# A change to a kernel

A Trainium2 kernel in raw Bass for eight cores. Each change is traced through the code before it is run; then its result is given, and at the end why.

## The inputs

From the reference program:

~~~python
kernel_name = 'mk_seq_preln_d1_jaxref_1024_64b1ea'
def setup_inputs(seed: int = 0):
    np.random.seed(seed)
    _w = jnp.asarray
    def _L0_attn_setup():
        import jax, jax.numpy as jnp
        import numpy as np
        N_IN = 1024
        KSIZE = 31
        PAD_L = 30
        HEADS = 16
        key = jax.random.key(seed)
        k1, k2 = jax.random.split(key)
        B, T, C = (2, 2048, N_IN)
        x = jax.random.normal(k1, (B, T, C), dtype=jnp.float32)
        w_lin = jax.random.normal(k2, (HEADS * KSIZE, C), dtype=jnp.float32) * (1.0 / np.sqrt(C))
        return {'x': x, 'w_lin': w_lin}
    _L0_attn_in = _L0_attn_setup()
    def _L0_ffn_setup():
        import jax, jax.numpy as jnp
        import numpy as np
        THRESH_FACTOR = 0.7
        def ternary_quantize(w):
            delta = THRESH_FACTOR * jnp.mean(jnp.abs(w))
            return jnp.where(w > delta, 1.0, jnp.where(w < -delta, -1.0, 0.0)).astype(w.dtype)
        key = jax.random.key(seed)
        k1, k2, k3 = jax.random.split(key, 3)
        B, S, D_IN, D_OUT = (8, 4096, 1024, 1024)
        inp = {'input': jax.random.normal(k1, (B, S, D_IN), dtype=jnp.float32), 'weight': jax.random.normal(k2, (D_OUT, D_IN), dtype=jnp.float32) * (1.0 / np.sqrt(D_IN)), 'alpha': jnp.ones((1,), dtype=jnp.float32), 'bias': jax.random.normal(k3, (D_OUT,), dtype=jnp.float32) * (1.0 / np.sqrt(D_IN))}
        return inp
    _L0_ffn_in = _L0_ffn_setup()
    _d = {
        "L0_attn_x": _L0_attn_in["x"],
        "L0_attn_w_lin": _L0_attn_in["w_lin"],
        "L0_ffn_weight": _L0_ffn_in["weight"],
        "L0_ffn_alpha": _L0_ffn_in["alpha"],
        "L0_ffn_bias": _L0_ffn_in["bias"],
    }
    _x0 = _d["L0_attn_x"]
    _d["L0_attn_x"] = jax.random.normal(jax.random.fold_in(jax.random.key(seed), 1), (4, 4096, 1024), dtype=_x0.dtype)
    del _x0
    return _d
~~~

## The kernel

This version passes the check below.

~~~python
import contextlib
import numpy as np
import concourse.bass as bass
import concourse.mybir as mybir
from concourse.bass_utils import run_bass_kernel_spmd
F32 = mybir.dt.float32
BF16 = mybir.dt.bfloat16
ALU = mybir.AluOpType
ACT = mybir.ActivationFunctionType
AX = mybir.AxisListType
NCORES = 8
T = 2048
C = 1024
H = 16
K = 31
R = 64
F = H * K
NT = T // 128
NC8 = C // 128
EPS = 1e-5
BROW = 128 * H
BWIN = 64 * H
SROW = BWIN + H
BOFF = 2 * H
NSTG = 2
LT = 1
LN = 2
LS = 3
LB = 3
LX = LB + 1
LA = LX + 1
LF = 7
NI = NT + LF
NX1 = 7
NBN = 3
NXT2 = LF - LX
NSM = 4
EPITCH = H
def build_nc():
    nc = bass.Bass("TRN2", target_bir_lowering=False)
    x_d = nc.dram_tensor("x", [T, C], F32, kind="ExternalInput")
    halo_d = nc.dram_tensor("halo", [32, C], F32, kind="ExternalInput")
    wl_d = nc.dram_tensor("wl", [128, NC8 * F], F32, kind="ExternalInput")
    wt_d = nc.dram_tensor("wt", [128, NC8 * C], F32, kind="ExternalInput")
    bias_d = nc.dram_tensor("bias", [1, C], F32, kind="ExternalInput")
    alpha_d = nc.dram_tensor("alpha", [1, 1], F32, kind="ExternalInput")
    out_d = nc.dram_tensor("out", [T, C], F32, kind="ExternalOutput")
    stage_d = nc.dram_tensor("stage", [NSTG * 128 * SROW + BOFF], BF16, kind="Internal")
    al = nc.alloc_sbuf_tensor
    xs = al("xs", [128, NT * C], F32)
    wtern_at = (nc.sbuf_base + 31) // 32 * 32
    wtern = al("wtern", [128, NC8 * C], BF16)
    wlf = nc.alloc_sbuf_tensor_at("wlf", [128, NC8 * F], F32, offset=wtern_at)
    wlb = al("wlb", [128, NC8 * F], BF16)
    biasb = al("biasb", [128, C], F32)
    xh = al("xh", [64, C], F32)
    ident = al("ident", [128, 128], BF16)
    xn = al("xn", [128, NX1 * C], BF16)
    xhs = al("xhs", [128, NX1 * C], BF16)
    xnT = al("xnT", [128, 2 * C], BF16)
    lg = al("lg", [128, 2 * F], F32)
    ex = al("ex", [128, 2 * K * EPITCH], F32)
    wn = al("wn", [128, 2 * F], BF16)
    zero = al("zero", [128, SROW - F], BF16)
    wtf = al("wtf", [128, NC8 * C], F32)
    bn_at = (nc.sbuf_base + 31) // 32 * 32
    bn = al("bn", [128, NBN * BROW], BF16)
    bnz = nc.alloc_sbuf_tensor_at("bnz", [128, NBN * BROW // 2], F32, offset=bn_at)
    bts = al("bts", [128, 2 * BROW], BF16)
    xn2 = al("xn2", [128, 2 * C], BF16)
    xn2T = al("xn2T", [128, NXT2 * C], BF16)
    onesf = al("onesf", [128, 128], F32)
    alphab = al("alphab", [128, 1], F32)
    nalpha = al("nalpha", [128, 1], F32)
    mhalf = al("mhalf", [128, 1], F32)
    st1 = al("st1", [128, (NT + 1) * 12], F32)
    st2 = al("st2", [128, NT * 12], F32)
    mv1 = al("mv1", [128, (NT + 1) * 2], F32)
    mv2 = al("mv2", [128, NT * 2], F32)
    ve1 = al("ve1", [128, NT + 1], F32)
    rs1 = al("rs1", [128, NT + 1], F32)
    nm1 = al("nm1", [128, NT + 1], F32)
    ve2 = al("ve2", [128, NT], F32)
    rp2 = al("rp2", [128, NT], F32)
    rs2 = al("rs2", [128, NT], F32)
    nm2 = al("nm2", [128, NT], F32)
    mx = al("mx", [128, NSM * H], F32)
    sums = al("sums", [128, NSM * H], F32)
    recs = al("recs", [128, NSM * H], F32)
    absp = al("absp", [128, 16], F32)
    dlt = al("dlt", [128, 2], F32)
    ps_t1 = nc.alloc_psum_tensor("ps_t1", [128, C], BF16)
    ps_t2 = nc.alloc_psum_tensor("ps_t2", [128, C], BF16)
    ps_wp = nc.alloc_psum_tensor("ps_wp", [128, 512], F32)
    ps_bt = nc.alloc_psum_tensor("ps_bt", [128, 1024], BF16)
    ps_pa = nc.alloc_psum_tensor("ps_pa", [128, C], F32)
    ps_ff = [nc.alloc_psum_tensor(f"ps_ff{i}", [128, 512], F32) for i in range(2)]
    stack = contextlib.ExitStack()
    def sem(name):
        return stack.enter_context(nc.semaphore(name))
    s_x = [sem(f"xl{i}") for i in range(NT)]
    s_halo = sem("halo")
    s_wl = [sem(f"wl{i}") for i in range(4)]
    s_wt = [sem(f"wt{i}") for i in range(4)]
    s_ba_ld = sem("bald")
    s_al_ld = sem("alld")
    s_prep = sem("prep")
    s_st = sem("st")
    s_mv1 = sem("mv1")
    s_ln1 = sem("ln1")
    s_n1h = sem("n1h")
    s_n1 = sem("n1")
    s_cast = sem("cast")
    s_casta = sem("casta")
    s_hs = [sem(f"hs{i}") for i in range(NX1)]
    s_t1 = sem("t1")
    s_te1 = sem("te1")
    s_wp = sem("wp")
    s_mx = sem("mx")
    s_sub = sem("sub")
    s_ex = sem("ex")
    s_sum = sem("sum")
    s_rec = sem("rec")
    s_mu = sem("mu")
    s_sw = [sem(f"sw{i}") for i in range(4)]
    s_rd = [sem(f"rd{i}") for i in range(NBN)]
    s_bt = sem("bt")
    s_ge = sem("ge")
    s_ag = sem("ag")
    s_x1 = sem("x1")
    s_st2 = sem("st2")
    s_mv2 = sem("mv2")
    s_ln2 = sem("ln2")
    s_n2 = sem("n2")
    s_ba = sem("ba")
    s_t2 = sem("t2")
    s_te2 = sem("te2")
    s_ff = sem("ff")
    s_out = sem("out")
    s_od = [sem(f"od{i}") for i in range(4)]
    s_absa = sem("absa")
    s_absv = sem("absv")
    s_abst = sem("abst")
    s_tot = sem("tot")
    s_dlt = sem("dlt")
    s_sg = sem("sg")
    s_tern = sem("tern")
    s_zd = sem("zd")
    s_zb = sem("zb")
    block = stack.enter_context(nc.Block())
    def xs_t(i, lo=0, n=C):
        return xs[:, i * C + lo:i * C + lo + n]
    def slot(t, i, n, size):
        s = i % n
        return t[:, s * size:(s + 1) * size]
    def hs_count(i):
        s, use = i % NX1, i // NX1
        return 32 * (use + 1) - (16 if s == 0 else 0)
    @block.sync
    def _(sync):
        sync.dma_start(xh[32:64, :], halo_d[:]).then_inc(s_halo, 16)
        def load_x(i):
            sync.dma_start(xs_t(i), x_d[i * 128:(i + 1) * 128, :]).then_inc(s_x[i], 16)
        load_x(0)
        load_x(1)
        for q in range(4):
            sync.dma_start(wlf[:, 2 * q * F:2 * (q + 1) * F],
                           wl_d[:, 2 * q * F:2 * (q + 1) * F]).then_inc(s_wl[q], 16)
        sync.dma_start(alphab[:], bass.AP(alpha_d, 0, [[0, 128], [1, 1]])).then_inc(s_al_ld, 16)
        load_x(2)
        def half_shift(i):
            sync.wait_ge(s_n1, i + 1)
            if i >= NX1:
                sync.wait_ge(s_ag, i - NX1 + 1)
            sync.dma_start(xhs[64:128, (i % NX1) * C:(i % NX1 + 1) * C],
                           xn[0:64, (i % NX1) * C:(i % NX1 + 1) * C]).then_inc(s_hs[i % NX1], 16)
            if i + 1 < NT:
                j = (i + 1) % NX1
                if i + 1 >= NX1:
                    sync.wait_ge(s_ag, i + 1 - NX1 + 1)
                sync.dma_start(xhs[0:64, j * C:(j + 1) * C],
                               xn[64:128, (i % NX1) * C:(i % NX1 + 1) * C]).then_inc(s_hs[j], 16)
        def stage_write(i):
            sync.wait_ge(s_mu, i + 1)
            if i == 0:
                sync.wait_ge(s_zd, 32)
            if i >= NSTG:
                j = i - NSTG
                sync.wait_ge(s_rd[j % NBN], 64 * (j // NBN + 1))
            sync.dma_start(bass.AP(stage_d, (i % NSTG) * 128 * SROW + BOFF, [[SROW, 128], [1, F]]),
                           wn[:, (i % 2) * F:(i % 2 + 1) * F]).then_inc(s_sw[i % 4], 16)
        def stage_read(i):
            sync.wait_ge(s_sw[i % 4], 16 * (i // 4 + 1))
            if i == 0:
                sync.wait_ge(s_zb, 2)
            if i >= NBN:
                sync.wait_ge(s_bt, 2 * (i - NBN) + 2)
            for j in range(4):
                at = (i % NBN) * BROW + 32 * (j % 2 + 1) * H
                sync.dma_start(bn[32 * j:32 * j + 32, at:at + BWIN],
                               bass.AP(stage_d, ((i % NSTG) * 128 + 32 * j) * SROW,
                                       [[BWIN, 32], [1, BWIN]])).then_inc(s_rd[i % NBN], 16)
        def store(i):
            sync.wait_ge(s_out, 2 * i + 2)
            sync.dma_start(out_d[i * 128:(i + 1) * 128, :], xs_t(i)).then_inc(s_od[i % 4], 16)
        sync.wait_ge(s_zb, 1)
        sync.dma_start(bass.AP(stage_d, BOFF + F, [[NSTG * SROW, 128], [SROW, NSTG], [1, SROW - F]]),
                       bass.AP(zero, 0, [[SROW - F, 128], [0, NSTG], [1, SROW - F]])).then_inc(s_zd, 16)
        sync.dma_start(bass.AP(stage_d, 0, [[BOFF, 1], [1, BOFF]]), zero[0:1, 0:BOFF]).then_inc(s_zd, 16)
        half_shift(0)
        half_shift(1)
        for n in range(NI):
            if n <= LF:
                if n + LN < NT:
                    half_shift(n + LN)
                if 0 <= n - 1 < NT:
                    stage_write(n - 1)
                if 0 <= n - 2 < NT:
                    stage_read(n - 2)
            else:
                if 0 <= n - 2 < NT:
                    stage_read(n - 2)
                if n + LN < NT:
                    half_shift(n + LN)
                if 0 <= n - 1 < NT:
                    stage_write(n - 1)
            if n >= 3 and n + 5 < NT:
                load_x(n + 5)
            if n == 4:
                sync.dma_start(biasb[:], bass.AP(bias_d, 0, [[0, 128], [1, C]])).then_inc(s_ba_ld, 16)
            if 0 <= n - LF < NT:
                store(n - LF)
        for q in range(4):
            sync.wait_ge(s_od[q], 16 * (NT // 4))
    @block.gpsimd
    def _(gpsimd):
        gpsimd.memset(zero[:], 0.0)
        gpsimd.drain().then_inc(s_zb, 1)
        gpsimd.memset(ident[:], 1.0)
        gpsimd.memset(mhalf[:], -0.5)
        gpsimd.memset(onesf[:], 1.0)
        gpsimd.drain()
        gpsimd.affine_select(ident[:], ident[:], [[-1, 128]], ALU.is_equal, 0.0, base=0,
                             channel_multiplier=1)
        gpsimd.memset(xhs[0:32, 0:C], 0.0)
        gpsimd.drain().then_inc(s_prep, 1)
        def ln1(k):
            p = slice(32, 64) if k == 0 else slice(0, 128)
            gpsimd.wait_ge(s_mv1, k + 1)
            gpsimd.tensor_scalar(ve1[p, k:k + 1], mv1[p, 2 * k + 1:2 * k + 2], EPS, None, ALU.add)
            gpsimd.drain()
            gpsimd.tensor_tensor(rs1[p, k:k + 1], ve1[p, k:k + 1], mhalf[p, :], ALU.pow)
            gpsimd.drain()
            gpsimd.tensor_scalar(nm1[p, k:k + 1], mv1[p, 2 * k:2 * k + 1], rs1[p, k:k + 1], -1.0,
                                 ALU.mult, ALU.mult).then_inc(s_ln1, 1)
        def ln2(i):
            gpsimd.wait_ge(s_mv2, i + 1)
            gpsimd.tensor_scalar(ve2[:, i:i + 1], mv2[:, 2 * i + 1:2 * i + 2], EPS, None, ALU.add)
            gpsimd.drain()
            gpsimd.tensor_tensor(rp2[:, i:i + 1], ve2[:, i:i + 1], mhalf[:], ALU.pow)
            gpsimd.drain()
            gpsimd.tensor_scalar(rs2[:, i:i + 1], rp2[:, i:i + 1], alphab[:, 0:1], None, ALU.mult)
            gpsimd.tensor_scalar(nm2[:, i:i + 1], mv2[:, 2 * i:2 * i + 1], rp2[:, i:i + 1],
                                 nalpha[:, 0:1], ALU.mult, ALU.mult).then_inc(s_ln2, 1)
        def weights_mul(i):
            gpsimd.wait_ge(s_rec, i + 1)
            if i >= 2:
                gpsimd.wait_ge(s_sw[(i - 2) % 4], 16 * ((i - 2) // 4 + 1))
            o, e = (i % 2) * F, (i % 2) * K * EPITCH
            gpsimd.tensor_tensor(
                bass.AP(wn, o, [[2 * F, 128], [H, K], [1, H]]),
                bass.AP(ex, e, [[2 * K * EPITCH, 128], [EPITCH, K], [1, H]]),
                bass.AP(recs, (i % NSM) * H, [[NSM * H, 128], [0, K], [1, H]]),
                ALU.mult).then_inc(s_mu, 1)
        def bias_add(i):
            gpsimd.wait_ge(s_n2, i + 1)
            if i == 0:
                gpsimd.wait_ge(s_ba_ld, 16)
            gpsimd.tensor_tensor(xs_t(i), xs_t(i), biasb[:], ALU.add).then_inc(s_ba, 1)
        ln1(0)
        gpsimd.drain()
        ln1(1)
        ln1(2)
        gpsimd.memset(bnz[:], 0.0)
        gpsimd.drain().then_inc(s_zb, 1)
        gpsimd.wait_ge(s_al_ld, 16)
        gpsimd.tensor_scalar(nalpha[:], alphab[:], -1.0, None, ALU.mult)
        gpsimd.drain()
        ln1(3)
        for n in range(NI):
            if 0 <= n - LA < NT:
                bias_add(n - LA)
            if 0 <= n - LX < NT:
                ln2(n - LX)
            if 0 <= n - 1 < NT:
                weights_mul(n - 1)
            if n + LS < NT:
                ln1(n + LS + 1)
        gpsimd.wait_ge(s_out, 2 * NT)
    @block.vector
    def _(vector):
        def stats1_in(k):
            if k == 0:
                return slice(32, 64), xh[32:64, 0:512], xh[32:64, 512:C]
            return slice(0, 128), xs_t(k - 1, 0, 512), xs_t(k - 1, 512, 512)
        def stats1_a(k):
            if k == 0:
                vector.wait_ge(s_halo, 16)
            else:
                vector.wait_ge(s_x[k - 1], 16)
            p, a, _ = stats1_in(k)
            vector.bn_stats(st1[p, 12 * k:12 * k + 6], a)
        def stats1_b(k):
            p, _, b = stats1_in(k)
            vector.bn_stats(st1[p, 12 * k + 6:12 * k + 12], b).then_inc(s_st, 1)
        def aggr1(k):
            p = stats1_in(k)[0]
            vector.wait_ge(s_st, k + 1)
            vector.bn_aggr(mv1[p, 2 * k:2 * k + 2], st1[p, 12 * k:12 * k + 12]).then_inc(s_mv1, 1)
        def residual(i):
            vector.wait_ge(s_ag, i + 1)
            vector.tensor_tensor(xs_t(i), ps_pa[:], xs_t(i), ALU.add).then_inc(s_x1, 1)
        def stats2(i):
            vector.wait_ge(s_x1, i + 1)
            vector.bn_stats(st2[:, 12 * i:12 * i + 6], xs_t(i, 0, 512))
            vector.bn_stats(st2[:, 12 * i + 6:12 * i + 12], xs_t(i, 512, 512)).then_inc(s_st2, 1)
        def aggr2(i):
            vector.wait_ge(s_st2, i + 1)
            vector.bn_aggr(mv2[:, 2 * i:2 * i + 2], st2[:, 12 * i:12 * i + 12]).then_inc(s_mv2, 1)
        def row_max(i):
            vector.wait_ge(s_wp, i + 1)
            vector.tensor_reduce(mx[:, (i % NSM) * H:(i % NSM + 1) * H].unsqueeze(2),
                                 bass.AP(ps_wp, 0, [[512, 128], [1, H], [H, K]]), AX.X, ALU.max,
                                 opt_input=False, opt_output=False).then_inc(s_mx, 1)
        def less_max(i):
            vector.wait_ge(s_mx, i + 1)
            if i >= 2:
                vector.wait_ge(s_ex, i - 1)
            vector.tensor_tensor(bass.AP(lg, (i % 2) * F, [[2 * F, 128], [H, K], [1, H]]),
                                 bass.AP(ps_wp, 0, [[512, 128], [H, K], [1, H]]),
                                 bass.AP(mx, (i % NSM) * H, [[NSM * H, 128], [0, K], [1, H]]),
                                 ALU.subtract).then_inc(s_sub, 1)
        def row_sums(i):
            vector.wait_ge(s_ex, i + 1)
            e = (i % 2) * K * EPITCH
            vector.tensor_reduce(sums[:, (i % NSM) * H:(i % NSM + 1) * H].unsqueeze(2),
                                 bass.AP(ex, e, [[2 * K * EPITCH, 128], [1, H], [EPITCH, K]]), AX.X, ALU.add,
                                 opt_input=False, opt_output=False).then_inc(s_sum, 1)
        def reciprocals(i):
            vector.wait_ge(s_sum, i + 1)
            vector.reciprocal(recs[:, (i % NSM) * H:(i % NSM + 1) * H], sums[:, (i % NSM) * H:(i % NSM + 1) * H]).then_inc(s_rec, 1)
        def out_half(i, hf):
            vector.wait_ge(s_ff, 2 * i + hf + 1)
            vector.wait_ge(s_ba, i + 1)
            vector.tensor_tensor(xs_t(i, 512 * hf, 512), ps_ff[hf][:], xs_t(i, 512 * hf, 512),
                                 ALU.add).then_inc(s_out, 1)
        for k in range(3):
            stats1_a(k)
            stats1_b(k)
            aggr1(k)
        for q in range(0, NC8, 2):
            vector.wait_ge(s_wl[q // 2], 16)
            vector.tensor_copy(wlb[:, q * F:(q + 1) * F], wlf[:, q * F:(q + 1) * F]).then_inc(s_cast, 1)
        stats1_a(3)
        stats1_b(3)
        aggr1(3)
        for n in range(NI):
            if 0 <= n - LX < NT:
                residual(n - LX)
            if 0 <= n - 1 < NT:
                row_sums(n - 1)
            if 0 <= n - LX < NT:
                stats2(n - LX)
            if 0 <= n - 1 < NT:
                reciprocals(n - 1)
            if 0 <= n - LX < NT:
                aggr2(n - LX)
            if n < NT:
                row_max(n)
            if n >= LX and n + LS < NT:
                stats1_a(n + LS + 1)
            if n < NT:
                less_max(n)
            if 0 <= n - LF < NT:
                out_half(n - LF, 0)
            if n < LX:
                stats1_a(n + LS + 1)
            if n + LS < NT:
                stats1_b(n + LS + 1)
            if 0 <= n - LF < NT:
                out_half(n - LF, 1)
            if n + LS < NT:
                aggr1(n + LS + 1)
            if 1 <= n <= 4:
                q = 2 * (n - 1)
                vector.wait_ge(s_wt[q // 2], 16)
                vector.tensor_reduce(absp[:, q:q + 1].unsqueeze(2), wtf[:, q * C:(q + 1) * C].unsqueeze(1),
                                     AX.X, ALU.add, apply_absolute_value=True).then_inc(s_absv, 1)
            if n == 4:
                vector.wait_ge(s_absv, 4)
                vector.wait_ge(s_absa, 4)
                vector.tensor_reduce(absp[:, 8:9].unsqueeze(2), absp[:, 0:8].unsqueeze(1), AX.X,
                                     ALU.add).then_inc(s_abst, 1)
                vector.wait_ge(s_tot, 1)
                vector.tensor_scalar(dlt[:, 0:1], ps_ff[0][:, 0:1], 0.7 / (C * C), None, ALU.mult).then_inc(s_dlt, 1)
            if n in (5, 6):
                for q in range(4 * (n - 5), 4 * (n - 5) + 4):
                    vector.wait_ge(s_sg, q + 1)
                    wt_q = wtern[:, q * C:(q + 1) * C]
                    vector.scalar_tensor_tensor(wt_q, wtf[:, q * C:(q + 1) * C], dlt[:, 0:1], wt_q,
                                                ALU.is_gt, ALU.min).then_inc(s_tern, 1)
    @block.scalar
    def _(scalar):
        def load_wt(q):
            scalar.dma_start(wtf[:, 2 * q * C:2 * (q + 1) * C],
                             wt_d[:, 2 * q * C:2 * (q + 1) * C]).then_inc(s_wt[q], 16)
        def load_x(i):
            scalar.dma_start(xs_t(i), x_d[i * 128:(i + 1) * 128, :]).then_inc(s_x[i], 16)
        def norm1(i):
            scalar.wait_ge(s_ln1, i + 2)
            if i >= NX1:
                scalar.wait_ge(s_ag, i - NX1 + 2)
            scalar.activation(slot(xn, i, NX1, C), xs_t(i), ACT.Identity, bias=nm1[:, i + 1:i + 2],
                              scale=rs1[:, i + 1:i + 2]).then_inc(s_n1, 1)
        def evac_t1(i):
            scalar.wait_ge(s_t1, i + 1)
            if i >= 2:
                scalar.wait_ge(s_wp, i - 1)
            scalar.copy(slot(xnT, i, 2, C), ps_t1[:]).then_inc(s_te1, 1)
        def exps(i):
            scalar.wait_ge(s_sub, i + 1)
            if i >= 2:
                scalar.wait_ge(s_mu, i - 1)
            o, e = (i % 2) * F, (i % 2) * K * EPITCH
            scalar.activation(bass.AP(ex, e, [[2 * K * EPITCH, 128], [EPITCH, K], [1, H]]),
                              bass.AP(lg, o, [[2 * F, 128], [H, K], [1, H]]), ACT.Exp).then_inc(s_ex, 1)
        def evac_band(i, g):
            scalar.wait_ge(s_bt, 2 * i + g + 1)
            if i >= 2 and g == 0:
                scalar.wait_ge(s_ag, i - 1)
            o = (i % 2) * BROW + g * 1024
            scalar.copy(bts[:, o:o + 1024], ps_bt[:]).then_inc(s_ge, 1)
        def norm2(i):
            scalar.wait_ge(s_ln2, i + 1)
            if i >= 2:
                scalar.wait_ge(s_t2, i - 1)
            scalar.activation(slot(xn2, i, 2, C), xs_t(i), ACT.Identity, bias=nm2[:, i:i + 1],
                              scale=rs2[:, i:i + 1]).then_inc(s_n2, 1)
        def evac_t2(i):
            scalar.wait_ge(s_t2, i + 1)
            if i >= NXT2:
                scalar.wait_ge(s_ff, 2 * (i - NXT2) + 2)
            scalar.copy(slot(xn2T, i, NXT2, C), ps_t2[:]).then_inc(s_te2, 1)
        scalar.wait_ge(s_ln1, 1)
        scalar.activation(xhs[32:64, 0:C], xh[32:64, :], ACT.Identity, bias=nm1[32:64, 0:1],
                          scale=rs1[32:64, 0:1]).then_inc(s_n1h, 1)
        norm1(0)
        evac_t1(0)
        norm1(1)
        for q in range(1, NC8, 2):
            scalar.wait_ge(s_wl[q // 2], 16)
            scalar.copy(wlb[:, q * F:(q + 1) * F], wlf[:, q * F:(q + 1) * F]).then_inc(s_casta, 1)
        load_x(3)
        load_wt(0)
        load_x(4)
        for n in range(NI):
            if n + LN < NT:
                norm1(n + LN)
            if 0 <= n - LB < NT:
                evac_band(n - LB, 0)
            if n + LT < NT:
                evac_t1(n + LT)
            if 0 <= n - LB < NT:
                evac_band(n - LB, 1)
            if 0 <= n - LX < NT:
                norm2(n - LX)
            if n < NT:
                exps(n)
            if 0 <= n - LX < NT:
                evac_t2(n - LX)
            if n < 3:
                load_wt(n + 1)
                load_x(n + 5)
            if 1 <= n <= 4:
                q = 2 * (n - 1) + 1
                scalar.wait_ge(s_wt[q // 2], 16)
                if q == 1:
                    scalar.wait_ge(s_cast, 4)
                    scalar.wait_ge(s_casta, 4)
                scalar.activation(wtern[:, q * C:(q + 1) * C], wtf[:, q * C:(q + 1) * C], ACT.Abs,
                                  accum_out=absp[:, q:q + 1]).then_inc(s_absa, 1)
            if n in (5, 6):
                scalar.wait_ge(s_dlt, 1)
                scalar.wait_ge(s_absa, 4)
                for q in range(4 * (n - 5), 4 * (n - 5) + 4):
                    scalar.activation(wtern[:, q * C:(q + 1) * C], wtf[:, q * C:(q + 1) * C], ACT.Sign,
                                      bias=dlt[:, 0:1]).then_inc(s_sg, 1)
    @block.tensor
    def _(tensor):
        tensor.wait_ge(s_prep, 1)
        def transposes1(i):
            tensor.wait_ge(s_n1, i + 1)
            if i >= 1:
                tensor.wait_ge(s_te1, i)
            src = slot(xn, i, NX1, C)
            for cc in range(NC8):
                mm = tensor.transpose(ps_t1[:, cc * 128:(cc + 1) * 128], src[:, cc * 128:(cc + 1) * 128],
                                      ident[:])
            mm.then_inc(s_t1, 1)
        def project(i):
            tensor.wait_ge(s_te1, i + 1)
            if i >= 1:
                tensor.wait_ge(s_sub, i)
            o = (i % 2) * C
            for cc in range(NC8):
                if i == 0:
                    tensor.wait_ge(s_casta if cc % 2 else s_cast, cc // 2 + 1)
                mm = tensor.matmul(ps_wp[:, 0:F], xnT[:, o + cc * 128:o + (cc + 1) * 128],
                                   wlb[:, cc * F:(cc + 1) * F], start=(cc == 0), stop=(cc == NC8 - 1))
            mm.then_inc(s_wp, 1)
        def band_transposes(i, g):
            if g == 0:
                tensor.wait_ge(s_rd[i % NBN], 64 * (i // NBN + 1))
            if 2 * i + g >= 1:
                tensor.wait_ge(s_ge, 2 * i + g)
            o = (i % NBN) * BROW
            for h in range(8):
                band = bass.AP(bn, o + 8 * g + h, [[NBN * BROW, 128], [H, 128]])
                mm = tensor.transpose(ps_bt[:, h * 128:(h + 1) * 128], band, ident[:])
            mm.then_inc(s_bt, 1)
        def aggregate(i):
            tensor.wait_ge(s_hs[i % NX1], hs_count(i))
            if i == 0:
                tensor.wait_ge(s_n1h, 1)
            if i >= 1:
                tensor.wait_ge(s_x1, i)
            o = (i % 2) * BROW
            cur, half = slot(xn, i, NX1, C), slot(xhs, i, NX1, C)
            for h in range(H):
                if h % 8 == 0:
                    tensor.wait_ge(s_ge, 2 * i + h // 8 + 1)
                for hf, src in ((0, half), (1, cur)):
                    q = o + h * 128 + 64 * hf
                    mm = tensor.matmul(ps_pa[64 * hf:64 * hf + 64, h * R:(h + 1) * R], bts[:, q:q + 64],
                                       src[:, h * R:(h + 1) * R], start=True, stop=True)
            mm.then_inc(s_ag, 1)
        def transposes2(i):
            tensor.wait_ge(s_n2, i + 1)
            if i >= 1:
                tensor.wait_ge(s_te2, i)
            src = slot(xn2, i, 2, C)
            for cc in range(NC8):
                mm = tensor.transpose(ps_t2[:, cc * 128:(cc + 1) * 128], src[:, cc * 128:(cc + 1) * 128],
                                      ident[:])
            mm.then_inc(s_t2, 1)
        def feed_forward(i, hf):
            if hf == 0:
                tensor.wait_ge(s_te2, i + 1)
            if i >= 1:
                tensor.wait_ge(s_out, 2 * (i - 1) + hf + 1)
            o = (i % NXT2) * C
            for cc in range(NC8):
                if i == 0 and hf == 0:
                    tensor.wait_ge(s_tern, cc + 1)
                mm = tensor.matmul(ps_ff[hf][:], xn2T[:, o + cc * 128:o + (cc + 1) * 128],
                                   wtern[:, cc * C + 512 * hf:cc * C + 512 * hf + 512],
                                   start=(cc == 0), stop=(cc == NC8 - 1))
            mm.then_inc(s_ff, 1)
        transposes1(0)
        for n in range(NI):
            if n < NT:
                project(n)
            if 0 <= n - LB < NT:
                band_transposes(n - LB, 0)
            if n + LT < NT:
                transposes1(n + LT)
            if 0 <= n - LF < NT:
                feed_forward(n - LF, 0)
            if 0 <= n - LB < NT:
                band_transposes(n - LB, 1)
            if 0 <= n - LF < NT:
                feed_forward(n - LF, 1)
            if 0 <= n - LB < NT:
                aggregate(n - LB)
            if 0 <= n - LX < NT:
                transposes2(n - LX)
            if n == 4:
                tensor.wait_ge(s_abst, 1)
                tensor.matmul(ps_ff[0][:, 0:1], onesf[:], absp[:, 8:9], start=True, stop=True).then_inc(s_tot, 1)
    stack.close()
    return nc
def make_inputs(x, wl, wf, al_, bi):
    x = np.asarray(x, dtype=np.float32)
    wl = np.asarray(wl, dtype=np.float32)
    wf = np.asarray(wf, dtype=np.float32)
    wl = wl.reshape(H, K, C).transpose(1, 0, 2).reshape(F, C)
    wlp = np.ascontiguousarray(wl.T.reshape(NC8, 128, F).transpose(1, 0, 2).reshape(128, NC8 * F))
    wtp = np.ascontiguousarray(wf.T.reshape(NC8, 128, C).transpose(1, 0, 2).reshape(128, NC8 * C))
    al_ = np.asarray(al_, dtype=np.float32).reshape(1, 1)
    bi = np.asarray(bi, dtype=np.float32).reshape(1, C)
    in_maps = []
    for c in range(NCORES):
        seq, half = c // 2, c % 2
        xs_ = np.ascontiguousarray(x[seq, half * T:(half + 1) * T])
        if half == 0:
            haloa = np.zeros((32, C), dtype=np.float32)
        else:
            haloa = np.ascontiguousarray(x[seq, half * T - 32:half * T])
        in_maps.append({"x": xs_, "halo": haloa, "wl": wlp, "wt": wtp, "bias": bi, "alpha": al_})
    return in_maps
def kernel(L0_attn_x, L0_attn_w_lin, L0_ffn_weight, L0_ffn_alpha, L0_ffn_bias):
    in_maps = make_inputs(L0_attn_x, L0_attn_w_lin, L0_ffn_weight, L0_ffn_alpha, L0_ffn_bias)
    nc = build_nc()
    res = run_bass_kernel_spmd(nc, in_maps, core_ids=list(range(NCORES)))
    out = np.empty((4, 4096, C), dtype=np.float32)
    for c in range(NCORES):
        seq, half = c // 2, c % 2
        out[seq, half * T:(half + 1) * T] = res.results[c]["out"]
    return out
~~~

## The check

Each version is built for the chip and then run in the instruction-level simulator with its race detector on. The run must end, and the outputs must be finite and agree with the reference within bounds. A version can fail by a data race, a semaphore race, a deadlock, NaN or inf, wrong values, a read of memory that it has not written, or a refusal by the build. The simulator fills memory that was never written with NaN and refuses most reads of bytes that still belong to an earlier tile. The race detector takes semaphore waits and drains, with what follows from them, as order. Queue order serves between TensorE's matmuls and transposes, except in the row-tile case below; on another engine it does not order a compute instruction's write after an earlier compute instruction's read, whatever the distance. It also counts as data races, when nothing orders them, two engines on one PSUM bank and 32-partition quadrant, reads included; two matmuls from different row tiles of one tiling mode into one bank and quadrant; and two Pool instructions in which different Q7 cores both read or both write the same 16 partitions, the cores being counted from each operand's start partition. A wait on an engine's compute instruction covers its earlier compute instructions. Most reads of SBUF or PSUM bytes last written under another tensor's name are refused, padding included.

## Change 1, to the kernel above

~~~diff
--- before.py
+++ after.py
@@ -22,7 +22,7 @@
 BWIN = 64 * H
 SROW = BWIN + H
 BOFF = 2 * H
-NSTG = 2
+NSTG = 4
 LT = 1
 LN = 2
 LS = 3
@@ -31,7 +31,7 @@
 LA = LX + 1
 LF = 7
 NI = NT + LF
-NX1 = 7
+NX1 = 13
 NBN = 3
 NXT2 = LF - LX
 NSM = 4
@@ -62,7 +62,6 @@
     ex = al("ex", [128, 2 * K * EPITCH], F32)
     wn = al("wn", [128, 2 * F], BF16)
     zero = al("zero", [128, SROW - F], BF16)
-    wtf = al("wtf", [128, NC8 * C], F32)
     bn_at = (nc.sbuf_base + 31) // 32 * 32
     bn = al("bn", [128, NBN * BROW], BF16)
     bnz = nc.alloc_sbuf_tensor_at("bnz", [128, NBN * BROW // 2], F32, offset=bn_at)
@@ -150,6 +149,8 @@
     block = stack.enter_context(nc.Block())
     def xs_t(i, lo=0, n=C):
         return xs[:, i * C + lo:i * C + lo + n]
+    def wtf(q, n=1):
+        return xs[:, (8 + q) * C:(8 + q + n) * C]
     def slot(t, i, n, size):
         s = i % n
         return t[:, s * size:(s + 1) * size]
@@ -158,16 +159,27 @@
         return 32 * (use + 1) - (16 if s == 0 else 0)
     @block.sync
     def _(sync):
-        sync.dma_start(xh[32:64, :], halo_d[:]).then_inc(s_halo, 16)
+        def load_halo():
+            sync.dma_start(xh[32:64, :], halo_d[:]).then_inc(s_halo, 16)
         def load_x(i):
+            if i >= NT - NC8:
+                sync.wait_ge(s_tern, i - (NT - NC8) + 1)
             sync.dma_start(xs_t(i), x_d[i * 128:(i + 1) * 128, :]).then_inc(s_x[i], 16)
-        load_x(0)
-        load_x(1)
-        for q in range(4):
+        def load_wl(q):
             sync.dma_start(wlf[:, 2 * q * F:2 * (q + 1) * F],
                            wl_d[:, 2 * q * F:2 * (q + 1) * F]).then_inc(s_wl[q], 16)
-        sync.dma_start(alphab[:], bass.AP(alpha_d, 0, [[0, 128], [1, 1]])).then_inc(s_al_ld, 16)
-        load_x(2)
+        def load_wt(q):
+            sync.dma_start(wtf(2 * q, 2),
+                           wt_d[:, 2 * q * C:2 * (q + 1) * C]).then_inc(s_wt[q], 16)
+        def load_alpha():
+            sync.dma_start(alphab[:], bass.AP(alpha_d, 0, [[0, 128], [1, 1]])).then_inc(s_al_ld, 16)
+        def load_bias():
+            sync.dma_start(biasb[:], bass.AP(bias_d, 0, [[0, 128], [1, C]])).then_inc(s_ba_ld, 16)
+        def clear_stage():
+            sync.wait_ge(s_zb, 1)
+            sync.dma_start(bass.AP(stage_d, BOFF + F, [[NSTG * SROW, 128], [SROW, NSTG], [1, SROW - F]]),
+                           bass.AP(zero, 0, [[SROW - F, 128], [0, NSTG], [1, SROW - F]])).then_inc(s_zd, 16)
+            sync.dma_start(bass.AP(stage_d, 0, [[BOFF, 1], [1, BOFF]]), zero[0:1, 0:BOFF]).then_inc(s_zd, 16)
         def half_shift(i):
             sync.wait_ge(s_n1, i + 1)
             if i >= NX1:
@@ -203,10 +215,16 @@
         def store(i):
             sync.wait_ge(s_out, 2 * i + 2)
             sync.dma_start(out_d[i * 128:(i + 1) * 128, :], xs_t(i)).then_inc(s_od[i % 4], 16)
-        sync.wait_ge(s_zb, 1)
-        sync.dma_start(bass.AP(stage_d, BOFF + F, [[NSTG * SROW, 128], [SROW, NSTG], [1, SROW - F]]),
-                       bass.AP(zero, 0, [[SROW - F, 128], [0, NSTG], [1, SROW - F]])).then_inc(s_zd, 16)
-        sync.dma_start(bass.AP(stage_d, 0, [[BOFF, 1], [1, BOFF]]), zero[0:1, 0:BOFF]).then_inc(s_zd, 16)
+        load_halo()
+        load_x(0)
+        load_x(1)
+        for q in range(4):
+            load_wl(q)
+        load_alpha()
+        load_x(2)
+        load_x(3)
+        load_x(4)
+        clear_stage()
         half_shift(0)
         half_shift(1)
         for n in range(NI):
@@ -224,10 +242,12 @@
                     half_shift(n + LN)
                 if 0 <= n - 1 < NT:
                     stage_write(n - 1)
-            if n >= 3 and n + 5 < NT:
+            if n < 4:
+                load_wt(n)
+            if n >= 0 and n + 5 < NT:
                 load_x(n + 5)
             if n == 4:
-                sync.dma_start(biasb[:], bass.AP(bias_d, 0, [[0, 128], [1, C]])).then_inc(s_ba_ld, 16)
+                load_bias()
             if 0 <= n - LF < NT:
                 store(n - LF)
         for q in range(4):
@@ -354,13 +374,32 @@
             vector.wait_ge(s_ba, i + 1)
             vector.tensor_tensor(xs_t(i, 512 * hf, 512), ps_ff[hf][:], xs_t(i, 512 * hf, 512),
                                  ALU.add).then_inc(s_out, 1)
+        def cast(q):
+            vector.wait_ge(s_wl[q // 2], 16)
+            vector.tensor_copy(wlb[:, q * F:(q + 1) * F], wlf[:, q * F:(q + 1) * F]).then_inc(s_cast, 1)
+        def abs_sum(q):
+            vector.wait_ge(s_wt[q // 2], 16)
+            vector.tensor_reduce(absp[:, q:q + 1].unsqueeze(2), wtf(q).unsqueeze(1),
+                                 AX.X, ALU.add, apply_absolute_value=True).then_inc(s_absv, 1)
+        def abs_total():
+            vector.wait_ge(s_absv, 4)
+            vector.wait_ge(s_absa, 4)
+            vector.tensor_reduce(absp[:, 8:9].unsqueeze(2), absp[:, 0:8].unsqueeze(1), AX.X,
+                                 ALU.add).then_inc(s_abst, 1)
+        def delta():
+            vector.wait_ge(s_tot, 1)
+            vector.tensor_scalar(dlt[:, 0:1], ps_ff[0][:, 0:1], 0.7 / (C * C), None, ALU.mult).then_inc(s_dlt, 1)
+        def ternary(q):
+            vector.wait_ge(s_sg, q + 1)
+            wt_q = wtern[:, q * C:(q + 1) * C]
+            vector.scalar_tensor_tensor(wt_q, wtf(q), dlt[:, 0:1], wt_q,
+                                        ALU.is_gt, ALU.min).then_inc(s_tern, 1)
         for k in range(3):
             stats1_a(k)
             stats1_b(k)
             aggr1(k)
         for q in range(0, NC8, 2):
-            vector.wait_ge(s_wl[q // 2], 16)
-            vector.tensor_copy(wlb[:, q * F:(q + 1) * F], wlf[:, q * F:(q + 1) * F]).then_inc(s_cast, 1)
+            cast(q)
         stats1_a(3)
         stats1_b(3)
         aggr1(3)
@@ -392,30 +431,15 @@
             if n + LS < NT:
                 aggr1(n + LS + 1)
             if 1 <= n <= 4:
-                q = 2 * (n - 1)
-                vector.wait_ge(s_wt[q // 2], 16)
-                vector.tensor_reduce(absp[:, q:q + 1].unsqueeze(2), wtf[:, q * C:(q + 1) * C].unsqueeze(1),
-                                     AX.X, ALU.add, apply_absolute_value=True).then_inc(s_absv, 1)
+                abs_sum(2 * (n - 1))
             if n == 4:
-                vector.wait_ge(s_absv, 4)
-                vector.wait_ge(s_absa, 4)
-                vector.tensor_reduce(absp[:, 8:9].unsqueeze(2), absp[:, 0:8].unsqueeze(1), AX.X,
-                                     ALU.add).then_inc(s_abst, 1)
-                vector.wait_ge(s_tot, 1)
-                vector.tensor_scalar(dlt[:, 0:1], ps_ff[0][:, 0:1], 0.7 / (C * C), None, ALU.mult).then_inc(s_dlt, 1)
+                abs_total()
+                delta()
             if n in (5, 6):
                 for q in range(4 * (n - 5), 4 * (n - 5) + 4):
-                    vector.wait_ge(s_sg, q + 1)
-                    wt_q = wtern[:, q * C:(q + 1) * C]
-                    vector.scalar_tensor_tensor(wt_q, wtf[:, q * C:(q + 1) * C], dlt[:, 0:1], wt_q,
-                                                ALU.is_gt, ALU.min).then_inc(s_tern, 1)
+                    ternary(q)
     @block.scalar
     def _(scalar):
-        def load_wt(q):
-            scalar.dma_start(wtf[:, 2 * q * C:2 * (q + 1) * C],
-                             wt_d[:, 2 * q * C:2 * (q + 1) * C]).then_inc(s_wt[q], 16)
-        def load_x(i):
-            scalar.dma_start(xs_t(i), x_d[i * 128:(i + 1) * 128, :]).then_inc(s_x[i], 16)
         def norm1(i):
             scalar.wait_ge(s_ln1, i + 2)
             if i >= NX1:
@@ -451,18 +475,32 @@
             if i >= NXT2:
                 scalar.wait_ge(s_ff, 2 * (i - NXT2) + 2)
             scalar.copy(slot(xn2T, i, NXT2, C), ps_t2[:]).then_inc(s_te2, 1)
-        scalar.wait_ge(s_ln1, 1)
-        scalar.activation(xhs[32:64, 0:C], xh[32:64, :], ACT.Identity, bias=nm1[32:64, 0:1],
-                          scale=rs1[32:64, 0:1]).then_inc(s_n1h, 1)
+        def norm_halo():
+            scalar.wait_ge(s_ln1, 1)
+            scalar.activation(xhs[32:64, 0:C], xh[32:64, :], ACT.Identity, bias=nm1[32:64, 0:1],
+                              scale=rs1[32:64, 0:1]).then_inc(s_n1h, 1)
+        def cast(q):
+            scalar.wait_ge(s_wl[q // 2], 16)
+            scalar.copy(wlb[:, q * F:(q + 1) * F], wlf[:, q * F:(q + 1) * F]).then_inc(s_casta, 1)
+        def abs_sum(q):
+            scalar.wait_ge(s_wt[q // 2], 16)
+            if q == 1:
+                scalar.wait_ge(s_cast, 4)
+                scalar.wait_ge(s_casta, 4)
+            scalar.activation(wtern[:, q * C:(q + 1) * C], wtf(q), ACT.Abs,
+                              accum_out=absp[:, q:q + 1]).then_inc(s_absa, 1)
+        def sign(q):
+            if q == 0:
+                scalar.wait_ge(s_dlt, 1)
+                scalar.wait_ge(s_absa, 4)
+            scalar.activation(wtern[:, q * C:(q + 1) * C], wtf(q), ACT.Sign,
+                              bias=dlt[:, 0:1]).then_inc(s_sg, 1)
+        norm_halo()
         norm1(0)
         evac_t1(0)
         norm1(1)
         for q in range(1, NC8, 2):
-            scalar.wait_ge(s_wl[q // 2], 16)
-            scalar.copy(wlb[:, q * F:(q + 1) * F], wlf[:, q * F:(q + 1) * F]).then_inc(s_casta, 1)
-        load_x(3)
-        load_wt(0)
-        load_x(4)
+            cast(q)
         for n in range(NI):
             if n + LN < NT:
                 norm1(n + LN)
@@ -478,23 +516,11 @@
                 exps(n)
             if 0 <= n - LX < NT:
                 evac_t2(n - LX)
-            if n < 3:
-                load_wt(n + 1)
-                load_x(n + 5)
             if 1 <= n <= 4:
-                q = 2 * (n - 1) + 1
-                scalar.wait_ge(s_wt[q // 2], 16)
-                if q == 1:
-                    scalar.wait_ge(s_cast, 4)
-                    scalar.wait_ge(s_casta, 4)
-                scalar.activation(wtern[:, q * C:(q + 1) * C], wtf[:, q * C:(q + 1) * C], ACT.Abs,
-                                  accum_out=absp[:, q:q + 1]).then_inc(s_absa, 1)
+                abs_sum(2 * (n - 1) + 1)
             if n in (5, 6):
-                scalar.wait_ge(s_dlt, 1)
-                scalar.wait_ge(s_absa, 4)
                 for q in range(4 * (n - 5), 4 * (n - 5) + 4):
-                    scalar.activation(wtern[:, q * C:(q + 1) * C], wtf[:, q * C:(q + 1) * C], ACT.Sign,
-                                      bias=dlt[:, 0:1]).then_inc(s_sg, 1)
+                    sign(q)
     @block.tensor
     def _(tensor):
         tensor.wait_ge(s_prep, 1)
@@ -566,6 +592,9 @@
                                    wtern[:, cc * C + 512 * hf:cc * C + 512 * hf + 512],
                                    start=(cc == 0), stop=(cc == NC8 - 1))
             mm.then_inc(s_ff, 1)
+        def abs_across():
+            tensor.wait_ge(s_abst, 1)
+            tensor.matmul(ps_ff[0][:, 0:1], onesf[:], absp[:, 8:9], start=True, stop=True).then_inc(s_tot, 1)
         transposes1(0)
         for n in range(NI):
             if n < NT:
@@ -585,8 +614,7 @@
             if 0 <= n - LX < NT:
                 transposes2(n - LX)
             if n == 4:
-                tensor.wait_ge(s_abst, 1)
-                tensor.matmul(ps_ff[0][:, 0:1], onesf[:], absp[:, 8:9], start=True, stop=True).then_inc(s_tot, 1)
+                abs_across()
     stack.close()
     return nc
 def make_inputs(x, wl, wf, al_, bi):
~~~

### Trace

1. The diff, in order.
 - `NSTG` goes from 2 to 4: DRAM `stage`, its zero fill and the reuse wait in `stage_write`.
 - `NX1` goes from 7 to 13: `xn`, `xhs`, the list `s_hs`, `hs_count`, and the `s_ag` waits in `half_shift` and `norm1`.
 - The tensor `wtf` is removed. `def wtf(q, n=1)` returns `xs[:, (8 + q) * C:...]`, so weight chunk q lies in x tile 8+q.
 - Sync: DMA helpers are named, and `load_x` gains `sync.wait_ge(s_tern, i - (NT - NC8) + 1)` for i >= 8. All x and weight loads move to this queue, with `load_wt(n)` for n < 4 and `load_x(n + 5)` from n = 0.
 - Vector: bodies become `cast`, `abs_sum`, `abs_total`, `delta` and `ternary`, called at the former places.
 - Scalar: DMA issues are removed; bodies become `norm_halo`, `cast`, `abs_sum` and `sign`.
 - Tensor: the matmul over `absp` becomes `abs_across`.

2. Space. Removing `wtf` frees 8·1024·4 = 32768 bytes per partition. `xn` and `xhs` each grow by 6·1024·2 = 12288 bytes, 24576 together. Usage falls by 8192 bytes.

3. Does the stage ring of 4 stay ordered? The zero fill covers 128·4 rows of SROW−F elements after BOFF+F. Its end is BOFF+F+511·SROW+(SROW−F) = BOFF+512·SROW, exactly the tensor's size. `stage_write(4)` reuses slot 0 and waits `s_rd[0]` at 64, which is all four reads of tile 0. A later read on that semaphore, tile 3, is gated by `s_bt` at 2, and `band_transposes(0, 0)` had itself waited for 64. The increments of two tiles do not mix there, so the count identifies tile 0.

4. Does the ring of 13 count correctly? `hs_count(0)` = 16, `hs_count(1)` = 32, `hs_count(13)` = 64−16 = 48 and `hs_count(15)` = 64. Slot 0 gets 16 from tile 0's own shift, then two increments of 16 for tile 13. `norm1(13)` waits `s_ag` at 13−13+2 = 2, covering the aggregates of tiles 0 and 1. `xn` slot 0 is also read by the shifts of tile 0, and `aggregate(1)` follows the arrival of both shifted pieces. The count closes it.

5. Are weight bytes written before they are read, and under that name? `load_wt(q)` writes `xs` tiles 8+2q and 9+2q and raises `s_wt[q]`. Both `abs_sum` helpers wait `s_wt[q // 2]` at 16. The scalar version also keeps the `s_cast` and `s_casta` waits at q == 1 before `wtern` overwrites `wlf`. No x load of tiles 8 to 15 precedes these: the prologue loads 0 to 4, and n = 0, 1, 2 load 5, 6, 7. The names agree, and the first reads are covered.

6. Is overwriting a weight chunk by x ordered after its last reader? Chunk q is read by the abs pass, then by `sign(q)`, then by `ternary(q)`, which waits `s_sg` at q+1. `load_x(8 + q)` waits `s_tern` at q+1, after `ternary(q)` and, through its `s_sg` wait, after `sign(q)`. The overwrite is therefore safe as a memory order. What remains is whether the awaited increments can occur.

7. Sync trips by hand. At n = 0 the queue issues `load_wt(0)` and `load_x(5)`; at n = 1, `load_wt(1)` and `load_x(6)`; at n = 2, `load_wt(2)` and `load_x(7)`. At n = 3 it runs `half_shift(5)`, `stage_write(2)`, `stage_read(1)`, `load_wt(3)`, and then `load_x(8)`, whose wait is `s_tern` >= 1. Everything later on this queue, `half_shift(6)` and `stage_write(3)` included, stands behind that wait. The only increment of `s_tern` is in Vector's `ternary`, first called at its n = 5.

8. Can Vector reach `ternary(0)`? Trip n = 4 first. `residual(0)` needs `aggregate(0)`, fed by `stage_read(0)` at sync n = 2 and by `half_shift(0)`. `stats1_a(8)` needs `s_x[7]`, issued at sync n = 2. `abs_total` needs four `s_absa` counts; the last, `abs_sum(7)` on Scalar, uses `s_wt[3]`, already issued. Scalar n = 4 also needs `evac_band(1, ·)`, fed by `stage_read(1)`, which precedes the blocked load, and `norm1(6)`, fed by tile 6, loaded at sync n = 1. Tensor n = 4 needs `aggregate(1)` with `s_hs[1]` at 32, both pieces issued, and then runs `abs_across`. Trip 4 can finish through `delta`.

9. Vector trip n = 5. `residual(1)` follows `aggregate(1)`; `row_sums(4)`, `stats2(1)` and `reciprocals(4)` have their inputs; `row_max(5)` follows `project(5)`, whose `evac_t1(5)` is in Scalar n = 4. Next is `if n >= LX and n + LS < NT: stats1_a(n + LS + 1)`. With LX = 3+1 = 4 and LS = 3 this is `stats1_a(9)`, which executes `vector.wait_ge(s_x[k - 1], 16)` with k−1 = 8. The sole increment of `s_x[8]` is the completion of `load_x(8)`.

10. Is there an escape from that wait? `ternary(0)` stands at the end of the same Vector trip, under `if n in (5, 6)`, after `stats1_a(9)`. Scalar no longer issues any x load. The vector stream cannot pass its own blocked wait: the Trainium skill's PSUM page states that the VectorE queue is strict FIFO. So Vector waits for `s_x[8]`, sync waits for `s_tern`, and `s_tern` stands behind Vector's wait. The cycle has no other entrant.

11. The old form had no such cycle: `wtf` had its own bytes and `load_x` had no `s_tern` wait. The new wait closes the overwrite of step 6, but its increment comes one place too late. Later tiles (9 against `s_tern` >= 2, and so on) are never reached.

12. Forecast. No race or illegal operand was found in the moved code, and everything preceding the cycle can complete. The two-queue cycle at `load_x(8)` and `stats1_a(9)` is met on every schedule, before any output is stored. The expected failure is a deadlock.

Verdict before the run: it deadlocks (chance of passing: 2 in 100).

### Result

The version deadlocked.

~~~text
DeadlockException: Deadlock detected!
simulate(): machine quiescent with 5 timeline(s) still parked — deadlock:
  Core 0: SP waits for DVE, DVE waits for SP.
  Core 0: SP is stuck at I-105 (EventSemaphore, just before kernel.py:167): tern (Sem187) is 0 and must be >= 1. DVE I-761 (TensorScalarPtr, kernel.py:395) would add 1, but comes 9 instructions after I-752, where DVE is stuck; 7 more instructions would add to it.
  Core 0: DVE is stuck at I-752 (EventSemaphore, just before kernel.py:332): xl8 (Sem108) is 0 and must be >= 16. SP I-106 (DMACopy, kernel.py:167) would add 16, but comes 1 instruction after I-105, where SP is stuck.
  Core 0: ACT is stuck at I-1178 (EventSemaphore, just before kernel.py:466): bt (Sem164) is 4 and must be >= 5. PE I-1685 (Matmult, kernel.py:555) would add 1, but comes 9 instructions after I-1676, where PE is stuck; 27 more instructions would add to it.
  Core 0: PE is stuck at I-1676 (EventSemaphore, just before kernel.py:555): rd2 (Sem163) is 0 and must be >= 64. SP I-113 (DMACopy, kernel.py:212) would add 16, but comes 8 instructions after I-105, where SP is stuck; 19 more instructions would add to it.
  Core 0: PL is stuck at I-403 (EventSemaphore, just before kernel.py:299): bald (Sem125) is 0 and must be >= 16. SP I-119 (DMACopy, kernel.py:177) would add 16, but comes 14 instructions after I-105, where SP is stuck.
~~~

## Trying a fix

Steps 9 and 10 found it: SP at `tern` 0 of 1 before `load_x(8)`, DVE at `xl8` 0 of 16 in `stats1_a(9)`. `ternary(0)` must precede trip 5's statistics, so the first `sign` and `ternary` groups must follow `delta` in trip 4; both engines need moving.

~~~diff
--- before.py
+++ after.py
@@ -436,6 +436,6 @@
                 abs_total()
                 delta()
-            if n in (5, 6):
-                for q in range(4 * (n - 5), 4 * (n - 5) + 4):
+            if n in (4, 5):
+                for q in range(4 * (n - 4), 4 * (n - 4) + 4):
                     ternary(q)
     @block.scalar
@@ -519,6 +519,6 @@
             if 1 <= n <= 4:
                 abs_sum(2 * (n - 1) + 1)
-            if n in (5, 6):
-                for q in range(4 * (n - 5), 4 * (n - 5) + 4):
+            if n in (4, 5):
+                for q in range(4 * (n - 4), 4 * (n - 4) + 4):
                     sign(q)
     @block.tensor
~~~

Trip 4 can reach `delta` without `load_x(8)`, so chunks 0 to 3 finish there and free tiles 8 to 11; chunks 4 to 7 finish in trip 5, before `stats1_a(13)` in trip 9. The new risk is Scalar waiting for `s_dlt` in trip 4, but the work that Tensor and Vector need stands before that wait. Bytes and counts stay the same. A hidden fault in later ring reuse remains possible but looks unlikely. Chance of passing: 93 in 100.

The patched version passed the check.

The run confirms that no wait cycle remains, and it passes through both rings; the patched version was not run on a chip. The patch cures the fault and keeps the weights in the x tiles. It gives up the spacing of the tail: Scalar now waits for `s_dlt` in trip 4, and `norm1(7)` follows the first signs. "must follow `delta` in trip 4" is too strong: by the code, the groups could also stand in trip 5, before `evac_band(2, 0)` on Scalar and before `stats1_a(9)` on Vector (not run). Neither hunk was tested alone.

## Why change 1 failed

The rule comes from the code and the message: an increment cannot release a wait if the increment stands behind a wait on its own queue that the blocked queue has to release by something queued behind its own blocked wait. Before the change `wtf` had its own bytes, so `load_x` needed no wait on weight work and could run ahead of `ternary`. A chip would hang too, by the same waits (not run).

The trace in hindsight. The forecast was right and reached the real cause. Steps 7 and 9 decided it, with the first part of step 10, and they hold.

Step 10 ends with "The cycle has no other entrant". That is too strong. `ternary(0)` also waits for `s_sg`, and in trip 5 Scalar reaches `sign(0)` only after `evac_band(2, 0)`. That evacuation needs `band_transposes(2, 0)`, which needs `stage_read(2)`, and this read is queued on sync behind `load_x(8)`. The message shows that chain too. Moving `stats1_a(9)` behind `ternary(0)` would therefore have left a second cycle; moving `sign` and `ternary` into trip 4 breaks both.

Step 8's claim that trip 4 finishes agrees with both runs. Recounted: `hs_count(13)` = 48, 8192 bytes freed, `s_tern` >= 1 for tile 8 and >= 2 for tile 9. The rings of 4 and 13 (steps 3 and 4) rested on the code alone in the first run, which stopped before tile 13; the patched version ran all 16 tiles with them and passed.

To carry over. When a buffer is moved onto bytes that a later load will fill, and the load is made to wait for the last reader, check that no engine on the path to that reader's increment waits earlier on its own queue for the load itself, or for anything queued behind that load.
